# A change to a kernel

A Trainium2 kernel in Tile. Each change is traced through the code before it is run; then its result is given, and at the end why.

## The reference

~~~python
import numpy as np
import jax
import jax.numpy as jnp
def _softmax(x, axis=-1):
    return jax.nn.softmax(x, axis=axis)
def _gelu(x):
    return jax.nn.gelu(x, approximate=True)
def _silu(x):
    return jax.nn.silu(x)
def _sigmoid(x):
    return jax.nn.sigmoid(x)
def _layernorm(x, axis=-1, eps=1e-05):
    m = jnp.mean(x, axis=axis, keepdims=True)
    v = jnp.var(x, axis=axis, keepdims=True)
    return (x - m) / jnp.sqrt(v + eps)
def _scatter_add(tgt, idx, src, axis=0):
    return tgt.at[idx].add(src)
def _segment_sum(src, seg, n):
    return jax.ops.segment_sum(src, seg, n)
kernel_name = 'mk_gnn_resnorm_d1_gnn_r8_e7dcf2'
def setup_inputs(seed: int=0):
    np.random.seed(seed)
    _w = jnp.asarray
    def _rec_inputs():
        import jax
        import jax.numpy as jnp
        _gk = jax.random.key(seed)
        x = -0.0008691 + 1 * jax.random.normal(jax.random.fold_in(_gk, 1), (12500, 128), jnp.float32)
        src = jax.random.randint(jax.random.fold_in(_gk, 2), (400000,), 0, 12500, jnp.int32)
        dst = jax.random.randint(jax.random.fold_in(_gk, 3), (400000,), 0, 12500, jnp.int32)
        _o = jnp.argsort(dst, stable=True)
        src = src[_o]
        dst = dst[_o]
        edge_type_2 = jax.random.randint(jax.random.fold_in(_gk, 12), (400000,), 0, 2, jnp.int32)
        return (x, src, dst, edge_type_2)
    x, src, dst, edge_type_2 = _rec_inputs()
    def _L0_gnn_setup():
        import jax, jax.numpy as jnp
        import numpy as np
        IN_DIM = 128
        OUT_DIM = 128
        N_NODES = 1250
        N_EDGES = 80000
        key = jax.random.key(seed)
        ks = jax.random.split(key, 9)
        X = jax.random.normal(ks[0], (N_NODES, IN_DIM), dtype=jnp.float32)
        edge_index = jax.random.randint(ks[1], (2, N_EDGES), 0, N_NODES, dtype=jnp.int64)
        edge_types = jax.random.randint(ks[2], (N_EDGES,), 0, 2, dtype=jnp.int64)
        s = 1.0 / np.sqrt(IN_DIM)
        W_data = jax.random.uniform(ks[3], (OUT_DIM, IN_DIM), minval=-s, maxval=s, dtype=jnp.float32)
        b_data = jax.random.uniform(ks[4], (OUT_DIM,), minval=-s, maxval=s, dtype=jnp.float32)
        W_control = jax.random.uniform(ks[5], (OUT_DIM, IN_DIM), minval=-s, maxval=s, dtype=jnp.float32)
        b_control = jax.random.uniform(ks[6], (OUT_DIM,), minval=-s, maxval=s, dtype=jnp.float32)
        W_self = jax.random.uniform(ks[7], (OUT_DIM, IN_DIM), minval=-s, maxval=s, dtype=jnp.float32)
        b_self = jax.random.uniform(ks[8], (OUT_DIM,), minval=-s, maxval=s, dtype=jnp.float32)
        return {'X': X, 'edge_index': edge_index, 'edge_types': edge_types, 'W_data': W_data, 'b_data': b_data, 'W_control': W_control, 'b_control': b_control, 'W_self': W_self, 'b_self': b_self}
    _L0_gnn_all = _L0_gnn_setup()
    _L0_gnn_in = {k: v for k, v in _L0_gnn_all.items() if k in ('W_data', 'b_data', 'W_control', 'b_control', 'W_self', 'b_self')}
    del _L0_gnn_all
    return {'x': x, 'src': src, 'dst': dst, 'edge_type_2': edge_type_2, 'L0_gnn_W_data': _L0_gnn_in['W_data'], 'L0_gnn_b_data': _L0_gnn_in['b_data'], 'L0_gnn_W_control': _L0_gnn_in['W_control'], 'L0_gnn_b_control': _L0_gnn_in['b_control'], 'L0_gnn_W_self': _L0_gnn_in['W_self'], 'L0_gnn_b_self': _L0_gnn_in['b_self']}
def reference(x, src, dst, edge_type_2, L0_gnn_W_data, L0_gnn_b_data, L0_gnn_W_control, L0_gnn_b_control, L0_gnn_W_self, L0_gnn_b_self):
    import jax
    import jax.numpy as jnp
    def _L0_gnn_ref(X, edge_index, edge_types, W_data, b_data, W_control, b_control, W_self, b_self):
        import jax, jax.numpy as jnp
        import numpy as np
        IN_DIM = 128
        OUT_DIM = 128
        N_NODES = 1250
        N_EDGES = 80000
        src, dst = (edge_index[0], edge_index[1])
        Xs = X[src]
        m_data = Xs @ W_data.T + b_data
        m_ctrl = Xs @ W_control.T + b_control
        msg = jnp.where((edge_types == 0)[:, None], m_data, m_ctrl)
        agg = jax.ops.segment_sum(msg, dst, num_segments=X.shape[0])
        out = agg + (X @ W_self.T + b_self)
        return jax.nn.relu(out)
    edge_index = jnp.stack([src, dst])
    x = _layernorm(x + _L0_gnn_ref(x, edge_index, edge_type_2, L0_gnn_W_data, L0_gnn_b_data, L0_gnn_W_control, L0_gnn_b_control, L0_gnn_W_self, L0_gnn_b_self), axis=-1)
    return x
_drawn_inputs = setup_inputs
def setup_inputs(seed=0):
    import zlib
    import numpy as np
    out = dict(_drawn_inputs(seed))
    spreads = {}
    factors = {'L0_gnn_b_self': 3.344}
    for name, (base, spread) in spreads.items():
        noise = np.random.default_rng([zlib.crc32(name.encode()), seed]).standard_normal(out[name].shape)
        drawn = base * np.exp(spread * noise) if base else spread * noise
        out[name] = jnp.asarray(drawn.astype(out[name].dtype))
    for name, factor in factors.items():
        out[name] = (out[name] * factor).astype(out[name].dtype)
    return out
~~~

## The kernel

This version passes the check below. Parts that the changes do not touch are left out, as marked.

~~~python
from contextlib import ExitStack
import concourse.bass as bass
import concourse.tile as tile
from concourse import mybir
from concourse._compat import with_exitstack
from concourse.masks import make_identity
FP = mybir.dt.float32
BF = mybir.dt.bfloat16
I32 = mybir.dt.int32
AF = mybir.ActivationFunctionType
OP = mybir.AluOpType
AX = mybir.AxisListType
PSUM = bass.MemoryType.PSUM
DRAM = bass.MemoryType.DRAM
P = 128
D = 128
N = 12500
E = 400000
NC = E // P
GC = 125
NG = NC // GC
GN = P * GC * N // E
PB = 5
PL = 25
EC = 20
CQ = EC // 4
NE = 5
NWIN = 2 * NE
LAG = 2
DPC = P * N // E
PAD = 10
PW = DPC + 2 * PAD
EW = 88
AW = PW + DPC * (PL - 1)
WMAX = max(AW, EW)
M0 = 50
R = 640
CAP = 32
NBLK = -(-N // P)
NQ = 25
NCELL = 4 * NQ
OVF = 64
TOP = 7
HOLD = 18
AHEAD = 14
ACC_ROWS = 99 * P
EPS = 1e-5
# ... lines 48 to 63 left out
):
    nc = tc.nc
    const = ctx.enter_context(tc.tile_pool(name="const", bufs=1))
    ident = const.tile([P, P], FP, name="ident")
    make_identity(nc, ident)
    eps = const.tile([P, 1], FP, name="eps")
    nc.vector.memset(eps, EPS)
    wT = const.tile([P, 3, D], FP, name="wT")
    brow = const.tile([1, 3, D], FP, name="brow")
    bad = const.tile([1, 1], I32, name="bad")
# ... lines 74 to 80 left out
def finish_rows(nc, fp, h, rows, k, eps, dest):
    st = fp.tile([P, 2, 6], FP, name="st")
    mv = fp.tile([P, 2, 2], FP, name="mv")
# ... lines 84 to 86 left out
    sd = fp.tile([P, 2], FP, name="sd")
    nc.scalar.activation(sd[:rows, :k], mv[:rows, :k, 1], AF.Sqrt, bias=eps[:rows])
    rs = fp.tile([P, 2], FP, name="rs")
    nc.vector.reciprocal(rs[:rows, :k], sd[:rows, :k])
    nm = fp.tile([P, 2], FP, name="nm")
    nc.vector.scalar_tensor_tensor(nm[:rows, :k], mv[:rows, :k, 0], -1.0, rs[:rows, :k], op0=OP.mult, op1=OP.mult)
    o = fp.tile([P, 2, D], FP, name="o")
# ... lines 94 to 97 left out
    nc.sync.dma_start(out=dest, in_=o[:rows, :k, :])
def merged(*streams):
    for _, _, u in sorted(((at, k, u) for k, us in enumerate(streams) for at, u in us), key=lambda t: t[:2]):
        u()
def evenly(units, a=0.0, b=1.0):
    return [(a + (b - a) * (k + 0.5) / len(units), u) for k, u in enumerate(units)]
def short_path(ctx, tc, const, ident, eps, wT, brow, bad, x, src, dst, etype, ws, bs, out):
    nc = tc.nc
    keep = ctx.enter_context(tc.tile_pool(name="keep", bufs=1))
    dram = ctx.enter_context(tc.tile_pool(name="dram", bufs=1, space=DRAM))
    scr = ctx.enter_context(tc.tile_pool(name="scr", bufs=3, space=DRAM))
    ld = ctx.enter_context(tc.tile_pool(name="ld", bufs=2))
    pre = ctx.enter_context(tc.tile_pool(name="pre", bufs=2))
    big = ctx.enter_context(tc.tile_pool(name="big", bufs=1))
    two = ctx.enter_context(tc.tile_pool(name="two", bufs=2))
    ps1 = ctx.enter_context(tc.tile_pool(name="ps1", bufs=1, space=PSUM))
    ps2 = ctx.enter_context(tc.tile_pool(name="ps2", bufs=2, space=PSUM))
    psg = ctx.enter_context(tc.tile_pool(name="psg", bufs=1, space=PSUM))
    def side():
        return ps1.tile([P, 512], FP, name="side")
    def windows(g):
        c = g * GC
        for i in range(NE):
            yield "p", i, c, PB
            yield "e", i, c + PB, EC
            c += PB + EC
    def sets(g):
        return NE if g % 4 == 0 else NE - 1
    def of_p(g, i):
        return PL if sets(g) < NE and i == NE - 1 else PB
    def edges(a, c, n):
        return a[c * P:(c + n) * P].rearrange("(p c) -> p c", c=n)
    rows_p = (NE - 1) * PB + PL
# ... lines 131 to 134 left out
    def load(g, kind):
        names = ("src", "dst", "typ")
        if kind == "e":
            raw[kind, g] = [ld.tile([P, NE, EC], I32, name=f"e{name}") for name in names]
            c = g * GC + starts["e"][0]
            for t, a in zip(raw[kind, g], (src, dst, etype)):
                at = a[c * P:(c + gap * (NE - 1)) * P].rearrange("(i k) -> i k", k=gap * P)[:, :EC * P]
                nc.sync.dma_start(out=t[:, :NE - 1, :], in_=at.rearrange("i (p c) -> p i c", c=EC))
                nc.sync.dma_start(out=t[:, NE - 1, :], in_=edges(a, c + gap * (NE - 1), EC))
        else:
            raw[kind, g] = [ld.tile([rows_p, P], I32, name=f"p{name}") for name in names]
            c = g * GC
            for t, a in zip(raw[kind, g], (src, dst, etype)):
                for i in range(NE):
                    b, n = c + starts["p"][i], PL if i == NE - 1 else PB
                    nc.sync.dma_start(
                        out=t[i * PB:i * PB + n, :], in_=a[b * P:(b + n) * P].rearrange("(c p) -> c p", p=P)
                    )
    first_i = {k: keep.tile([1, NG, NE], I32, name=f"first_{k}") for k in "ep"}
    def load_first(kind):
        for k, i, c, _ in windows(0):
            if k == kind:
                nc.sync.dma_start(
                    out=first_i[k][:, :, i:i + 1],
                    in_=dst.rearrange("(o g e) -> o g e", o=1, g=NG)[:, :, c * P:c * P + 1],
                )
    load_first("e")
    load(0, "e")
    load_first("p")
    near_i = keep.tile([rows_p, NG], I32, name="near_i")
    for kind, i, c, _ in windows(0):
        if kind == "p":
            n = PL if i == NE - 1 else PB
            nc.sync.dma_start(
                out=near_i[i * PB:i * PB + n, :],
                in_=dst.rearrange("(o g e) -> o g e", o=1, g=NG)[:, :, c * P].to_broadcast([n, NG]),
            )
    load(0, "p")
    early, pro = ExitStack(), ExitStack()
    parted = []
    x3 = keep.tile([P, NBLK, 3, D], BF, name="x3")
    rows3 = dram.tile([N, 3 * D], BF, name="rows3")
    step = 14
    def split_x(pool):
        tiles, units = {}, []
        pieces = [(b, min(step, NBLK - b), P) for b in range(0, NBLK, step)]
        b, m, _ = pieces.pop()
        pieces += [(b, m - 1, P), (b + m - 1, 1, N - (NBLK - 1) * P)]
        def at(t, b, m, rows):
            return t[b * P:b * P + (m - 1) * P + rows, :].rearrange("(k p) d -> p k d", p=rows)
        def fetch(b, m, rows):
            t = tiles[b] = pool.tile([P, step, D], FP, name="xt")[:rows, :m, :]
            nc.scalar.dma_start(out=t, in_=at(x, b, m, rows))
        def split(b, m, rows):
            t = tiles.pop(b)
            h, mm, lo = (x3[:rows, b:b + m, j, :] for j in range(3))
            nc.scalar.copy(h, t)
            nc.vector.tensor_sub(t, t, h)
            nc.scalar.copy(mm, t)
            parted.append(nc.vector.tensor_sub(lo, t, mm))
        def store():
            for b, m, rows in pieces:
                nc.sync.dma_start(
                    out=at(rows3, b, m, rows), in_=x3[:rows, b:b + m].rearrange("p k j d -> p k (j d)")
                )
        ahead = 4
        for p in pieces[:ahead]:
            fetch(*p)
        for k, p in enumerate(pieces):
            def unit(k=k, p=p):
                split(*p)
                if k + ahead < len(pieces):
                    fetch(*pieces[k + ahead])
            units.append(unit)
        return units, store
    split_units, store_rows = split_x(pro.enter_context(tc.tile_pool(name="pro", bufs=4)))
    tmp = early.enter_context(tc.tile_pool(name="tmp", bufs=1))
    wn = tmp.tile([P, 3, D], FP, name="wn")
    bias = keep.tile([P, 2, D], BF, name="bias")
    nc.vector.memset(bias, 0.0)
    for i, (w, b) in enumerate(zip(ws, bs)):
        nc.sync.dma_start(out=wn[:, i, :], in_=w)
        nc.sync.dma_start(out=brow[:, i, :], in_=b.rearrange("(o d) -> o d", o=1))
    def iota(shape, pattern, base, mult, name):
        t = tmp.tile([P] + shape, I32, name=name)
        nc.gpsimd.iota(t, pattern=pattern, base=base, channel_multiplier=mult)
        return t
    def table(n, base, name):
        t = keep.tile([P, n], BF, name=name)
        nc.vector.tensor_copy(t, iota([n], [[1, n]], base, 0, f"{name}_i"))
        return t
    cell_col = keep.tile([P, NCELL], BF, name="cell_col")
# ... lines 227 to 232 left out
    ident_b = keep.tile([P, P], BF, name="ident_b")
    nc.vector.tensor_copy(ident_b, ident)
    lane_f = keep.tile([P, 1], FP, name="lane_f")
    nc.vector.tensor_copy(lane_f, iota([1], [[0, 1]], 0, 1, "i3"))
    zero = keep.tile([P, 1], FP, name="zero")
    nc.vector.memset(zero, 0.0)
    start1 = keep.tile([P, 1], FP, name="start1")
# ... lines 240 to 242 left out
    left = keep.tile([P, 1], FP, name="left")
# ... lines 244 to 248 left out
    blks = [keep.tile([P, NE, 2 * EC], BF, name=f"blk{k}") for k in range(3)]
    for t in blks:
        nc.vector.memset(t, -1.0)
    slot_col = keep.tile([P, TOP, OVF], BF, name="slot_col")
    nc.vector.tensor_copy(slot_col, iota([TOP, OVF], [[-1, TOP], [1, OVF]], 0, 0, "i5"))
    om_all = keep.tile([P, TOP + 1, OVF], BF, name="om_all")
    nc.vector.memset(om_all, 0.0)
    ltri = keep.tile([P, 4, P], BF, name="ltri")
    free, own = iota([4, P], [[P // 4, 4], [1, P]], 0, 0, "i6"), iota([4], [[P // 4, 4]], 0, 1, "i7")
    own_f = tmp.tile([P, 4], FP, name="own_f")
# ... lines 259 to 263 left out
    one_col = keep.tile([P, P], BF, name="one_col")
    nc.vector.memset(one_col, 0.0)
    nc.vector.memset(one_col[:, 0:6], 1.0)
    scale = tmp.tile([1, 2, P], BF, name="scale")
    nc.vector.memset(scale[:, 0, :], 128.0)
    nc.vector.memset(scale[:, 1, :], 1.0)
    worst = keep.tile([P, 3, P], FP, name="worst")
    nc.vector.memset(worst, 0.0)
    over_n = keep.tile([P, len(each_e)], BF, name="over_n")
    halves = tmp.tile([1, 2, NG * NE], I32, name="halves")
# ... lines 274 to 277 left out
    halves_b = tmp.tile([1, 2, NG * NE], BF, name="halves_b")
# ... lines 279 to 282 left out
    node0 = keep.tile([P, NG, NE], FP, name="node0")
    nc.vector.tensor_copy(node0, fin0[:, :NG * NE].rearrange("p (g w) -> p g w", w=NE))
    def places_after(ins):
        with tc.issue_after(ins.ins):
            places_and_weights()
    def places_and_weights():
        near = raw["near"] = keep.tile([rows_p, NG], FP, name="near")
        from_i = tmp.tile([rows_p, 1], I32, name="from_i")
        from_f = tmp.tile([rows_p, 1], FP, name="from_f")
        nc.gpsimd.iota(from_i, pattern=[[0, 1]], base=-PAD, channel_multiplier=DPC)
        nc.vector.tensor_copy(from_f, from_i)
        for k in range(1, NE):
            ge = raw[f"ge{k}"] = tmp.tile([rows_p, 1], FP, name=f"ge{k}")
# ... lines 296 to 300 left out
        nc.vector.tensor_scalar(near, near_i, from_f, None, op0=OP.add)
        place = tmp.tile([1, 2, NG, NWIN], FP, name="place")
        ref = tmp.tile([1, NG, NE, 2], I32, name="ref")
        nc.gpsimd.iota(ref, pattern=[[GN, NG], [0, NE], [-PAD, 2]], base=PAD - M0, channel_multiplier=0)
        ref = ref.rearrange("o g e k -> o g (e k)")
        least = tmp.tile([1, NG, NWIN], FP, name="least")
        for i, (_, _, c, _) in enumerate(windows(0)):
            nc.vector.memset(least[:, :, i:i + 1], float(max(0, c * DPC - PAD)))
        for at, k in enumerate("pe"):
# ... lines 310 to 315 left out
        place_i = raw["place"] = keep.tile([1, NG, NWIN], I32, name="place_i")
# ... lines 317 to 323 left out
    b_parts = dram.tile([3, 3, D], BF, name="b_parts")
    def bparts():
        part = tmp.tile([1, 3, 3, D], BF, name="part")
        rest = tmp.tile([1, 3, D], FP, name="rest")
        nc.vector.tensor_copy(part[:, 0], brow)
        nc.vector.tensor_tensor(rest, brow, part[:, 0], op=OP.subtract)
        nc.vector.tensor_copy(part[:, 1], rest)
        nc.vector.tensor_tensor(part[:, 2], rest, part[:, 1], op=OP.subtract)
        nc.sync.dma_start(
            out=b_parts.rearrange("j i d -> (j i d)").rearrange("(o e) -> o e", o=1),
            in_=part.rearrange("o j i d -> o (j i d)"),
        )
    def bias_rows():
        for at in [at + k for at in range(0, P, CAP) for k in (0, 3)]:
            nc.sync.dma_start(out=bias[at:at + 3, :, :], in_=b_parts[:, 0:2, :])
        nc.sync.dma_start(out=bias[6:9, 0, :], in_=b_parts[:, 2, :])
    codes = {}
    def code_of(rel, typ, width, k, kind):
        rows, n = rel.shape
        w = worst[:rows, k, :n]
        nc.vector.scalar_tensor_tensor(w, rel, float(1 - width), w, op0=OP.add, op1=OP.max)
        nc.vector.scalar_tensor_tensor(w, rel, -1.0, w, op0=OP.mult, op1=OP.max)
        second = pre.tile([rows, n], FP, name=f"{kind}sec")
        nc.vector.tensor_scalar(second, typ, 0.0, float(width), op0=OP.not_equal, op1=OP.mult)
        code = pre.tile([rows, n], FP, name=f"{kind}code")
        nc.vector.scalar_tensor_tensor(code, rel, 1.0 if kind == "e" else 0.0, second, op0=OP.add, op1=OP.add)
        return code
    def twice(name, t):
        t2 = pre.tile(list(t.shape) + [2], BF, name=name, bufs=3)
        nc.scalar.copy(t2, t.rearrange("p (n o) -> p n o", o=1).to_broadcast(list(t2.shape)))
        return t2
    def prep_p(g):
        s, d, t = raw.pop(("p", g))
        n = rows_p
        sf = pre.tile([n, P], FP, name="psf")
        rel = pre.tile([n, P], FP, name="prel")
        def first():
            nc.vector.tensor_copy(sf, s)
            nc.vector.tensor_scalar(rel, d, raw["near"][:, g:g + 1], None, op0=OP.subtract)
            codes["n", g] = code_of(rel, t, PW, 0, "p")
        def then():
            ps = side()
            nc.tensor.transpose(ps[:, :n], sf, ident[:n, :n])
            nc.tensor.transpose(ps[:, 128:128 + n], codes.pop(("n", g)), ident[:n, :n])
            idx = pre.tile([P, n], I32, name="pidx", bufs=3)
            nc.scalar.copy(idx, ps[:, :n])
            codes["p", g] = (idx, twice("pcol2", ps[:, 128:128 + n]))
        return [first, then]
    def prep_e(g):
        s, d, t = (a.rearrange("p i c -> p (i c)") for a in raw.pop(("e", g)))
        n = NE * EC
        rel = pre.tile([P, n], FP, name="erel")
        shape = [P, NE, EC]
        nc.vector.tensor_tensor(
            rel.rearrange("p (i c) -> p i c", c=EC), d.rearrange("p (i c) -> p i c", c=EC),
            node0[:, g].rearrange("p (i o) -> p i o", o=1).to_broadcast(shape), op=OP.subtract,
        )
        code = code_of(rel, t, EW, 1, "e")
        parts = pre.tile([P, 2, n], I32, name="parts")
        nc.vector.tensor_single_scalar(parts[:, 0, :], s, 7, op=OP.logical_shift_right)
        nc.vector.tensor_single_scalar(parts[:, 1, :], s, 127, op=OP.bitwise_and)
        blk = blks[g % 3]
        nc.scalar.copy(blk[:, :, EC:], parts[:, 0, :].rearrange("p (i c) -> p i c", c=EC))
        pk = pre.tile([P, n], FP, name="pk")
        nc.vector.scalar_tensor_tensor(pk, s, 256.0, code, op0=OP.mult, op1=OP.add)
        vals2 = pre.tile([P, n, 2, 2], BF, name="vals2", bufs=3)
        for v, val in enumerate((parts[:, 1, :], code)):
            nc.scalar.copy(vals2[:, :, v, :], val.rearrange("p (n o) -> p n o", o=1).to_broadcast([P, n, 2]))
        codes["e", g] = (blk, twice("blk2", parts[:, 0, :]), vals2, pk)
    slots, placed = {}, []
    def select(sel, col, code2):
        rows, n, width = sel.shape
        shape = [rows, n, width // 2, 2]
        nc.vector.tensor_tensor(
            sel.rearrange("p n (w t) -> p n w t", t=2),
            col[:rows].rearrange("p (o w t) -> p o w t", o=1, t=2).to_broadcast(shape),
            code2.rearrange("p n (o t) -> p n o t", o=1).to_broadcast(shape),
            op=OP.is_equal,
        )
        return sel
    def spare_slots(w, at):
# ... lines 405 to 407 left out
        def over_before():
            nc.tensor.matmul(
                at["ahead"][:, 500:501], ltri[:, 0, :], over_n[:, w:w + 1], start=True, stop=True, skip_group_check=True
            )
        def over_matrix():
            s["om"] = om_all.rearrange("p k o -> p (k o)")
            nc.vector.tensor_scalar(om_all[:, :TOP], slot_col, at["ahead"][:, 500:501], None, op0=OP.is_equal)
        def turn():
            for k in range(TOP):
                nc.tensor.matmul(
                    at["rk"][:, 504:507], s["om"][:, k * OVF:k * OVF + P], s["bits"][:, :, k],
                    start=(k == 0), stop=(k == TOP - 1), skip_group_check=True,
                )
        def keep():
            code = s["code"][:OVF, NQ - 1:NQ]
            nc.scalar.copy(code, at["rk"][:OVF, 506:507].rearrange("p (n o) -> p n o", o=1).to_broadcast(list(code.shape)))
            part = two.tile([OVF, 2], FP, name="part")
            nc.scalar.copy(part, at["rk"][:OVF, 504:506])
            idx = two.tile([OVF, 1], I32, name="idx")
            nc.scalar.activation(idx, part[:, 0:1], AF.Identity, bias=part[:, 1:2], scale=128.0)
            s["idx"] = idx
        return [over_before, over_matrix, turn, keep]
    def give_slots(w):
# ... lines 431 to 434 left out
        def behind():
            return tc.issue_after(placed[0].ins) if w > 1 else ExitStack()
        def block_matrix():
            O = s["held"] = two.tile([P, EC * NCELL], BF, name="O")
            s["O"] = O.rearrange("p (c j) -> p c j", j=NCELL)
            select(s["O"], cell_col, blk2)
        def same_lane():
            eq = big.tile([P, EC, EC], BF, name="eq")
            shape = [P, EC, EC // 2, 2]
            run = bass.AP(tensor=blk.tensor, offset=blk.offset, ap=[blk.ap[0], [1, EC], [2, EC // 2], [1, 2]])
            with behind():
                nc.vector.tensor_tensor(
                    eq.rearrange("p a (b t) -> p a b t", t=2),
                    blk2.rearrange("p a (o t) -> p a o t", o=1).to_broadcast(shape),
                    run,
                    op=OP.is_equal,
                )
            s["eq"] = eq
        def fours():
            h = s["prod"] = big.tile([P, EC, NCELL], BF, name="prod")
            with behind():
                nc.vector.tensor_add(h[:, :2 * CQ], s["O"][:, :2 * CQ], s["O"][:, 2 * CQ:])
            nc.vector.tensor_add(h[:, 2 * CQ:3 * CQ], h[:, :CQ], h[:, CQ:2 * CQ])
        def before():
            s["ahead"] = side()
            cols = s["ahead"][:, :CQ * NCELL].rearrange("p (c j) -> p c j", j=NCELL)
            for a in range(4):
                cells = slice(a * NQ, (a + 1) * NQ)
                nc.tensor.matmul(
                    cols[:, :, cells], ltri[:, a, :], s["prod"][:, 2 * CQ:3 * CQ, cells],
                    start=(a == 0), stop=(a == 3), skip_group_check=True,
                )
            spares = s["spares"] = spare_slots(w - 1, s)
            spares[0]()
        def ranks():
            ahead = two.tile([P, NCELL], BF, name="ahead")
# ... lines 471 to 483 left out
            found = two.tile([P, EC], FP, name="found")
            nc.vector.tensor_reduce(found, half[:, :, :26], AX.X, OP.add)
            rank = s["rank"] = two.tile([P, EC, 2], BF, name="rank")
            nc.vector.tensor_copy(rank, found.rearrange("p (c o) -> p c o", o=1).to_broadcast([P, EC, 2]))
        def over():
            key = two.tile([P, EC], FP, name="key")
            nc.vector.scalar_tensor_tensor(key, s["rank"][:, :, 0], CAP - 0.5, pk, op0=OP.is_ge, op1=OP.mult)
            top = two.tile([P, 8], FP, name="top")
            nc.vector.max(top, key)
            full = two.tile([P, 8], FP, name="full")
# ... lines 494 to 496 left out
            top_i = two.tile([P, 8], I32, name="top_i")
            nc.vector.tensor_copy(top_i, top)
            bits = two.tile([P, 3, 8], I32, name="bits")
# ... lines 500 to 504 left out
            s["bits"] = two.tile([P, 3, 8], BF, name="bits_b")
            nc.scalar.copy(s["bits"], bits)
        def rank_matrix():
            rm = select(big.tile([P, EC, CAP], BF, name="rm"), rank_col, s["rank"])
            rv = s["rv"] = two.tile([P, EC, 2, CAP], BF, name="rv")
            shape = [P, EC, 2, CAP // 2, 2]
            placed[:] = [nc.vector.tensor_tensor(
                rv.rearrange("p c v (r t) -> p c v r t", t=2),
                rm.rearrange("p c (o r t) -> p c o r t", o=1, t=2).to_broadcast(shape),
                vals2.rearrange("p c v (o t) -> p c v o t", o=1).to_broadcast(shape),
                op=OP.mult,
            )]
        def put():
            s["rk"] = side()
            for c in range(EC):
                m = P if c < EC - 1 else NCELL
                nc.tensor.matmul(
                    s["rk"][:m, :2 * CAP], s["held"][:, c * NCELL:c * NCELL + m], s["rv"][:, c].rearrange("p v r -> p (v r)"),
                    start=(c == 0), stop=(c == EC - 1), skip_group_check=True,
                )
        def spread():
            cell = s["cell"] = two.tile([P, 2 * CAP], BF, name="cell")
            nc.scalar.copy(cell, s["rk"][:, :2 * CAP])
            there = scr.tile([NCELL, CAP], BF, name="there")
            nc.sync.dma_start(out=there[:, :], in_=cell[:NCELL, :CAP])
            pick = s["pick"] = two.tile([P, NCELL, CAP], BF, name="pick")
            nc.sync.dma_start(
                out=pick.rearrange("p j r -> p (j r)"),
                in_=there.rearrange("(o j) r -> o (j r)", o=1).to_broadcast([P, NCELL * CAP]),
            )
        def turn_codes():
            for a in range(4):
                nc.tensor.matmul(
                    s["rk"][CAP * a:CAP * (a + 1), 100:100 + NQ], s["cell"][:, CAP:], ident_b[:, a * NQ:(a + 1) * NQ],
                    start=True, stop=True, skip_group_check=True,
                )
        def keep_codes():
            s["spares"][2]()
            rk = s["rk"]
            code = s["code"] = two.tile([P, NQ, 2], BF, name="code")
            at = rk[:, 100:100 + NQ].rearrange("p (n o) -> p n o", o=1)
            nc.scalar.copy(code, at.to_broadcast(list(code.shape)))
            s["spares"][3]()
        s["tiled"] = {4: [put, spread], 5: [turn_codes, keep_codes]}
        return s, [(0.58, block_matrix), (0.6, fours), (0.66, same_lane)], [
            (0.1, before), (0.31, ranks), (0.33, lambda: s["spares"][1]()), (0.35, rank_matrix), (0.75, over),
        ]
    def pick_matrix(w):
        def half(a, b):
            t = slots[w]["pick"][:, a:b].rearrange("p j r -> p (j r)")
            with tc.issue_after(placed[0].ins):
                nc.vector.tensor_scalar(t, t, lane_f, None, op0=OP.is_equal)
        return [(0.6, lambda: half(0, NCELL))]
    acc, added, parts_in = {}, [], {}
    def sums():
        return ps2.tile([P, 512], FP, name="sums")
    def cells_of(ps, width, k):
        return ps[:, k * 2 * width:(k + 1) * 2 * width]
    def add_rows(out, msg, sel, start, stop):
        for j in range(3):
            last = nc.tensor.matmul(
                out, msg[:, j * D:(j + 1) * D], sel, start=(start and j == 0), stop=stop, skip_group_check=True
            )
        return last
    lap = R - GN
    acc_start = dram.tile([P, 4, R], FP, name="acc_start")
    def begin_acc(g):
        if g not in acc:
            acc[g] = fp.tile([P, 4, R], FP, name="acc")
# ... lines 574 to 586 left out
    def pass_on(g):
        assert parts_in[g] == NE + sets(g)
        if g + 1 < NG:
            begin_acc(g + 1)
            added.append(nc.vector.tensor_add(acc[g + 1][:, :, :lap], acc[g + 1][:, :, :lap], acc[g][:, :, GN:]))
    def accumulate(g, i, ps, wide, width):
        begin_acc(g)
        parts_in[g] = parts_in.get(g, 0) + 1
        with tc.issue_after(added[-2].ins) if len(added) > 1 else ExitStack():
            at = nc.vector.value_load(raw["place"][0:1, g, i:i + 1], min_val=0, max_val=R - WMAX)
        win = acc[g][:, :, bass.ds(at, width)]
        added.append(nc.vector.tensor_add(win, win, ps[:, :4 * wide].rearrange("p (a w) -> p a w", w=wide)[:, :, :width]))
    to_fetch = [(g, i, c) for g in range(NG) for i in range(NE) for c in range(of_p(g, i))]
    fetched, due, spare = [], [], []
    def fetch():
        g, i, c = to_fetch.pop(0)
        msg = mp.tile([P, 3 * D], BF, name="msg")
        at = i * PB + c
        fetched.append(msg)
        return nc.gpsimd.indirect_dma_start(
            out=msg, out_offset=None, in_=rows3[:, :],
            in_offset=bass.IndirectOffsetOnAxis(ap=codes["p", g][0][:, at:at + 1], axis=0),
        )
    def paced(now, gate):
        if spare:
            gather = spare.pop()()
        elif to_fetch and due[len(due) - len(to_fetch)] <= now:
            gather = fetch()
        else:
            return
        tc.add_manual_dep(
            gather.ins, gate.ins.name,
            mybir.DependencyInfo(mybir.DependencyClass.Sync, mybir.DependencyReason.DATA), reason="paced",
        )
    def gathered(g, i):
        n = of_p(g, i)
        s = {}
        def choose():
            sel = sp.tile([P, PL, 2 * PW], BF, name="psel")[:, :n]
            s["sel"] = select(sel, near_col, codes["p", g][1][:, i * PB:i * PB + n])
        def chunk(c):
            s["msg"] = fetched.pop(0)
            if c == 0:
                s["ps"] = sums()
# ... lines 631 to 639 left out
        return evenly([lambda c=c: chunk(c) for c in range(n)])
    def spare_rows(w):
        msg = slots[w]["last"] = two.tile([P, 3 * D], BF, name="last")
        return nc.gpsimd.indirect_dma_start(
            out=msg[:OVF, :], out_offset=None, in_=rows3[:, :],
            in_offset=bass.IndirectOffsetOnAxis(ap=slots[w]["idx"], axis=0),
        )
    def picked(w, tiled, ending, before):
# ... lines 648 to 651 left out
        def choose(q0, n):
            sel = select(sp.tile([P, 10, 2 * EW], BF, name="esel")[:, :n], code_col, slots[w]["code"][:, q0:q0 + n])
            for k in range(n):
                s["sel"][q0 + k] = sel[:, k]
        def pick(ps, q, a0=0):
            for a in range(a0, 4):
                last = nc.tensor.matmul(
                    ps[CAP * a:CAP * (a + 1), :], slots[w]["pick"][:, a * NQ + q, :],
                    x3[:, 4 * q + a - a0].rearrange("p j d -> p (j d)"), start=True, stop=True, skip_group_check=True,
                )
            return last
        def rows(q, n, room, half=False):
            ps = psg.tile([P, room, 512], FP, name=f"got{room}")
            msg = two.tile([P, room, 3 * D], BF, name=f"emsg{room}")
            for k in range(n):
                last = pick(ps[:, k, :3 * D], q + k)
                s["msg"][q + k] = msg[:, k, :]
            if half:
                last = pick(ps[:, n, :3 * D], NQ - 1, 2)
            nc.scalar.copy(msg[:, :n], ps[:, :n, :3 * D])
            if half:
                nc.scalar.copy(s["msg"][NQ - 1][OVF:, :], ps[OVF:, n, :3 * D])
            return last
        def count(q):
            if q == 0:
                s["ps"] = sums()
            nc.tensor.matmul(
                cells_of(s["ps"], EW, 1)[CAP * (q % 4):CAP * (q % 4 + 1), :], one_col[:, :CAP], s["sel"][q],
                start=(q < 4), stop=(q + 4 >= NQ), skip_group_check=True,
            )
        def add(q0, q1):
            done = [
                add_rows(cells_of(s["ps"], EW, 0), s["msg"].pop(q), s["sel"][q], False, q == NQ - 1)
                for q in range(q0, q1)
            ]
            return done[len(done) // 2 - 1], done[-1]
        def unit(t):
            if t == 1 and w > 0:
                spare.append(lambda: spare_rows(w))
            if t == 3:
                assert not spare
                s["msg"][NQ - 1] = slots[w]["last"]
            paced(w + (t + 0.5) / turns, rows(bounds[t], 2, 2))
            gate = rows(bounds[t] + 2, bounds[t + 1] - bounds[t] - 2, 3, t == 3)
            if t == 0:
                choose(0, 10)
                gates = ending() or [gate]
            if t == 1:
                choose(10, 9)
            if t == 3:
                choose(19, NQ - 19)
            if t > 0:
                for q in range(bounds[t - 1], bounds[t]):
                    count(q)
            if t == 1 and before:
                before()
            if t > 0:
                gates = add(bounds[t - 1], bounds[t])
            paced(w + (t + 1) / turns, gates[0])
            if t == 2:
                paced(w + (t + 1) / turns, gates[-1])
            for u in tiled.get(t, []):
                u()
        def end():
            for q in range(bounds[turns - 1], NQ):
                count(q)
            early, *more = tiled.get(turns, [lambda: None])
            early()
            gates = add(bounds[turns - 1], NQ)
            for u in more:
                u()
            accumulate(g, 2 * i + 1, s["ps"], EW, EW)
            return gates
        return evenly([lambda t=t: unit(t) for t in range(turns)]), end
    soon = {NE - 2: (0, 1, 2), NE - 1: (3, 4)}
    assert (starts["p"][NE - 1]) * DPC - PAD >= 3 * (P - 3)
    def finish(g, ks):
        full = P - 3
        tiles = []
        for k in ks:
            a, b = min(k * full, GN), min(k * full + full, GN + M0)
            a = M0 if g == 0 and k == 0 else a
            tiles.append((g * GN - M0 + a, a, b - a))
        return finish_batch(g, tiles)
    def finish_batch(g, tiles):
# ... lines 737 to 739 left out
        def begin():
            s["xs"] = fp.tile([P, 4, D], FP, name="xs")
            for i, (_, _, rows) in enumerate(tiles):
                if rows < full:
                    nc.vector.memset(s["xs"][:, i, :], 1.0)
            for i, (n, _, rows) in enumerate(tiles):
                nc.sync.dma_start(out=s["xs"][:rows, i, :], in_=x[n:n + rows, :])
        def counts():
            a, b = tiles[0][1], tiles[-1][1] + tiles[-1][2]
            cnt = fp.tile([P, 2, 512], BF, name="cnt", bufs=1)
            s["cnt"] = cnt[:, :, :b - a]
            nc.scalar.copy(s["cnt"], acc[g][:, 2:4, a:b])
            nc.vector.scalar_tensor_tensor(
                s["cnt"], s["cnt"], left, acc[g][:, 2:4, a:b], op0=OP.mult, op1=OP.add
            )
        def turn():
            ps = side()
            s["xT"] = fp.tile([P, 512], FP, name="xT", bufs=1)
            for i, (_, _, rows) in enumerate(tiles):
                nc.tensor.transpose(ps[:, i * P:i * P + rows], s["xs"][:rows, i, :], ident[:rows, :rows])
            for i, (_, _, rows) in enumerate(tiles):
                nc.scalar.copy(s["xT"][:, i * P:i * P + rows], ps[:, i * P:i * P + rows])
        def product(i):
            if i == 0:
                s["ph"] = side()
            _, c, rows = tiles[i]
            terms = [(s["xT"][:, i * P:i * P + rows], wT[:, 2, :])]
            terms += [(acc[g][:, t, c:c + rows], wT[:, t, :]) for t in range(2)]
            at = c - tiles[0][1]
            terms += [(s["cnt"][:, t, at:at + rows], bias[:, t, :]) for t in range(2)]
            for j, (left, right) in enumerate(terms):
                nc.tensor.matmul(
                    s["ph"][:rows, i * D:(i + 1) * D], left, right, start=(j == 0), stop=(j == len(terms) - 1)
                )
        def norm():
            h = s["h"] = fp.tile([P, 4, D], FP, name="h")
            st = fp.tile([P, 4, 6], FP, name="st")
            mv = s["mv"] = fp.tile([P, 4, 2], FP, name="mv")
# ... lines 778 to 786 left out
        def write():
            h, mv = s["h"], s["mv"]
            rows = full
            sd = fp.tile([P, 4], FP, name="sd")
            nc.scalar.activation(sd[:rows, :k], mv[:rows, :k, 1], AF.Sqrt, bias=eps[:rows])
            rs = fp.tile([P, 4], FP, name="rs")
            nc.vector.reciprocal(rs[:rows, :k], sd[:rows, :k])
            nm = fp.tile([P, 4], FP, name="nm")
# ... lines 795 to 804 left out
    begun = {}
    def last_spares():
        at = {"ahead": side()}
        s = spare_slots(pairs - 1, at)
        def turn():
            at["rk"] = side()
            s[2]()
        return {5: [lambda: None, turn, s[3]]}, [(0.1, s[0]), (0.33, s[1])]
    def check_all():
        far = keep.tile([P, 5], FP, name="far")
# ... lines 815 to 819 left out
        nc.vector.tensor_reduce(far[:, 4:5], pf[:, :pairs], AX.X, OP.max)
        nc.vector.tensor_scalar(far[:, 4:5], far[:, 4:5], float(OVF), None, op0=OP.subtract)
        nc.vector.tensor_single_scalar(far, far, 0.0, op=OP.is_gt)
        nc.tensor.transpose(pf[:5, 128:128 + P], far, ident)
        most4 = keep.tile([5, 1], FP, name="most4")
        nc.vector.tensor_reduce(most4, pf[:5, 128:128 + P], AX.X, OP.max)
        nc.tensor.transpose(pf[:1, 256:261], most4, ident[:5, :5])
        one_i = keep.tile([1, 1], FP, name="one_i")
        nc.vector.tensor_reduce(one_i, pf[:1, 256:261], AX.X, OP.max)
        nc.vector.tensor_copy(bad, one_i)
    def begin_slots(w):
        slots[w], a, b = give_slots(w)
        begun[w] = b
        return [u for _, u in a]
    def all_slots(w):
        units = begin_slots(w) + [u for _, u in begun.pop(w)]
        return units + [u for t in sorted(slots[w]["tiled"]) for u in slots[w]["tiled"][t]]
    split_units.pop(0)()
    prep_e(0)
    merged([(1.5, lambda: places_after(parted[2]))], evenly(all_slots(0) + all_slots(1)), evenly(split_units))
    bparts()
    early.close()
    pro.close()
    mp = ctx.enter_context(tc.tile_pool(name="msg", bufs=HOLD))
    sp = ctx.enter_context(tc.tile_pool(name="sel", bufs=2))
    fp = ctx.enter_context(tc.tile_pool(name="fin", bufs=2))
    merged(pick_matrix(0))
    for u in begin_slots(2):
        u()
    store_rows()
    spare_rows(0)
    bias_rows()
    load(1, "e")
    load(1, "p")
    for u in prep_p(0):
        u()
    chunks, closed, rest = {}, {}, []
    total = sum(of_p(g, i) for g in range(NG) for i in range(NE))
    n = 0
    for p in range(NG * NE):
        for _, u in gathered(*divmod(p, NE)):
            at = LAG + (n + 0.5) * (pairs - LAG) / total
            chunks.setdefault(int(at), []).append((at % 1, u))
            due.append(at)
            n += 1
        closed.setdefault(int(at), []).append(p)
    due[:] = [(LAG - 0.1) * (k + 0.5) / AHEAD for k in range(AHEAD)] + due[:-AHEAD]
    def ending():
        pass
    for w in range(pairs):
        g, i = each_e[w]
        more = []
        if i == 1 and g + 1 < NG:
            more.append((0.1, lambda: prep_e(g + 1)))
        if i == 1 and g + 1 < NG:
            more += evenly(prep_p(g + 1), 0.1, 0.7)
        if i == 3 and g + 2 < NG:
            load(g + 2, "e")
            load(g + 2, "p")
        tiled, begin = {}, []
        if w + 2 < pairs:
            tiled, begin = slots[w + 2]["tiled"], begun.pop(w + 2)
        elif w + 2 == pairs:
            tiled, begin = last_spares()
        if w + 3 < pairs:
            more += [(0.55, lambda: [u() for u in begin_slots(w + 3)])]
        if w + 1 == pairs:
            closes = [at for at, _ in chunks[w]][-1 - of_p(NG - 1, NE - 1)]
            (xs, *most), (xs2, cnt2, turn2, *last) = (finish(NG - 1, soon[i]) for i in (NE - 2, NE - 1))
            more += [(0.05, xs), (0.06, xs2), (0.98, turn2), (0.3, check_all)] + evenly(most, closes + 0.01, 0.97)
        units, ending = picked(w, tiled, ending, begin.pop(0)[1] if begin else None)
        merged(
            chunks.pop(w, []),
            units,
            begin,
            pick_matrix(w + 1) if w + 1 < pairs else [],
            more,
            evenly(rest, 0.1),
        )
        slots.pop(w)
        rest = []
        for p in closed.pop(w, []):
            gp, ip = divmod(p, NE)
            if ip == NE - 1:
                rest.append(lambda gp=gp: pass_on(gp))
                if gp < NG - 1:
                    rest += finish(gp, range(4))
                if gp + 2 < NG:
                    rest.append(lambda gp=gp: begin_acc(gp + 2))
    ending()
    for u in rest + [cnt2] + last:
        u()
def long_path(ctx, tc, ident, eps, wT, brow, x, src, dst, etype, out):
    nc = tc.nc
    dram = ctx.enter_context(tc.tile_pool(name="dram", bufs=1, space=DRAM))
    lc = ctx.enter_context(tc.tile_pool(name="lconst", bufs=1))
    lw = ctx.enter_context(tc.tile_pool(name="lwork", bufs=3))
    lps = ctx.enter_context(tc.tile_pool(name="lps", bufs=1, space=PSUM))
    blocks = [(t, min(2, N // P - t), P) for t in range(0, N // P, 2)] + [(N // P, 1, N % P)]
    table = dram.tile([2 * N, D], FP, name="table")
    acc = dram.tile([ACC_ROWS, D], FP, name="acc")
    zeros = lc.tile([P, 33 * D], FP, name="zeros")
# ... lines 922 to 925 left out
    ones = lc.tile([1, P], FP, name="lones")
    nc.vector.memset(ones, 1.0)
    before = lc.tile([P, P], FP, name="before")
# ... lines 929 to 932 left out
    spare_i = lc.tile([P, 1], I32, name="spare_i")
    nc.gpsimd.iota(spare_i, pattern=[[0, 1]], base=N, channel_multiplier=1)
    spare = lc.tile([P, 1], FP, name="spare")
    nc.vector.tensor_copy(spare, spare_i)
    def rows_T(t, k, rows):
        xt = lw.tile([P, 2, D], FP, name="lx")
        n0, nn = t * P, (k - 1) * P + rows
        nc.scalar.dma_start(out=xt[:rows, :k, :], in_=x[n0:n0 + nn, :].rearrange("(k p) d -> p k d", p=rows))
        pT = lps.tile([P, 2, P], FP, name="lpT")
        for i in range(k):
            nc.tensor.transpose(pT[:, i, :rows], xt[:rows, i, :], ident[:rows, :rows])
        xT = lw.tile([P, 2, P], FP, name="lxT")
        nc.scalar.copy(xT[:, :k, :rows], pT[:, :k, :rows])
        return xt, xT
    table2 = table.rearrange("(n t) d -> n (t d)", t=2)
    for t, k, rows in blocks:
        n0, nn = t * P, (k - 1) * P + rows
        _, xT = rows_T(t, k, rows)
        y = lw.tile([P, 2, 2 * D], FP, name="y")
        for i in range(k):
            pY = lps.tile([P, 2 * D], FP, name="pY")
# ... lines 954 to 957 left out
    def column(a, c):
        t = lw.tile([P, 1], I32, name="col_i")
        nc.sync.dma_start(out=t, in_=a.rearrange("(c p o) -> c p o", p=P, o=1)[bass.ds(c, 1)].rearrange("c p o -> p (c o)"))
        f = lw.tile([P, 1], FP, name="col_f")
        return t, f
    with tc.For_i(0, NC, 1) as c:
# ... lines 964 to 967 left out
        row = lw.tile([P, 1], I32, name="row")
# ... lines 969 to 971 left out
        away = lw.tile([P, 1], FP, name="away")
        nc.vector.tensor_sub(away, spare, d_f)
        msg = lw.tile([P, D], FP, name="lmsg")
# ... lines 975 to 977 left out
        pd = lps.tile([P, P], FP, name="pd")
        nc.tensor.transpose(pd, d_f.to_broadcast([P, P]), ident)
        same = lw.tile([P, P], FP, name="same")
        nc.vector.tensor_scalar(same, pd, d_f, None, op0=OP.is_equal)
        prior = lw.tile([P, P], FP, name="prior")
        nc.vector.tensor_mul(prior, same, before)
        dup = lw.tile([P, 1], FP, name="dup")
        nc.vector.tensor_reduce(dup, prior, AX.X, OP.max)
        to = lw.tile([P, 1], I32, name="to")
        nc.vector.tensor_scalar(to, dup, away, d_f, op0=OP.mult, op1=OP.add)
        pm = lps.tile([P, D], FP, name="pm")
        nc.tensor.matmul(pm, same, msg, start=True, stop=True)
        old = lw.tile([P, D], FP, name="old")
# ... lines 991 to 997 left out
    for t, k, rows in blocks:
        n0, nn = t * P, (k - 1) * P + rows
        at = lambda a: a[n0:n0 + nn, :].rearrange("(k p) d -> p k d", p=rows)
        xt, xT = rows_T(t, k, rows)
        s = lw.tile([P, 2, D], FP, name="s")
        nc.sync.dma_start(out=s[:rows, :k, :], in_=at(acc))
        ph = lps.tile([P, 2, D], FP, name="lph")
# ... lines 1005 to 1008 left out
        h = lw.tile([P, 2, D], FP, name="h")
# ... lines 1010 to 1013 left out
_INS = [
# ... lines 1015 to 1017 left out
def kernel(**inputs):
# ... lines 1019 to 1023 left out
    for name in _INS:
        a = _np.ascontiguousarray(inputs[name])
        arrays[f"in_{name}_dram"] = a
        args.append(
            nc.dram_tensor(f"in_{name}_dram", a.shape, mybir.dt.from_np(a.dtype), kind="ExternalInput").ap()
        )
    args.append(nc.dram_tensor("out_0_dram", (N, D), FP, kind="ExternalOutput").ap())
# ... lines 1031 to 1035 left out
~~~

## The check

Each version is built for the chip and then run in the instruction-level simulator with its race detector on. The run must end, and the outputs must be finite and agree with the reference within bounds. A version can fail by a data race, a semaphore race, a deadlock, NaN or inf, wrong values, a read of memory that it has not written, or a refusal by the build. The simulator fills memory that was never written with NaN and refuses most reads of bytes that still belong to an earlier tile. Tile gives a tile its slot at its first write; tiles of one tag take their slots in the order in which the code first writes them, while other ready work may be reordered; a deadlock over slots is found when the kernel is built. The race detector takes semaphore waits and drains, with what follows from them, as order. Queue order serves between TensorE's matmuls and transposes, except in the row-tile case below; on another engine it does not order a compute instruction's write after an earlier compute instruction's read, whatever the distance. It also counts as data races, when nothing orders them, two engines on one PSUM bank and 32-partition quadrant, reads included; two matmuls from different row tiles of one tiling mode into one bank and quadrant; and two Pool instructions in which different Q7 cores both read or both write the same 16 partitions, the cores being counted from each operand's start partition. A wait on an engine's compute instruction covers its earlier compute instructions. Most reads of SBUF or PSUM bytes last written under another tensor's name are refused, padding included.

## Change 1, to the kernel above

~~~diff
--- before.py
+++ after.py
@@ -160,16 +160,6 @@
                 )
     load_first("e")
     load(0, "e")
-    load_first("p")
-    near_i = keep.tile([rows_p, NG], I32, name="near_i")
-    for kind, i, c, _ in windows(0):
-        if kind == "p":
-            n = PL if i == NE - 1 else PB
-            nc.sync.dma_start(
-                out=near_i[i * PB:i * PB + n, :],
-                in_=dst.rearrange("(o g e) -> o g e", o=1, g=NG)[:, :, c * P].to_broadcast([n, NG]),
-            )
-    load(0, "p")
     early, pro = ExitStack(), ExitStack()
     parted = []
     x3 = keep.tile([P, NBLK, 3, D], BF, name="x3")
@@ -184,30 +174,40 @@
             return t[b * P:b * P + (m - 1) * P + rows, :].rearrange("(k p) d -> p k d", p=rows)
         def fetch(b, m, rows):
             t = tiles[b] = pool.tile([P, step, D], FP, name="xt")[:rows, :m, :]
-            nc.scalar.dma_start(out=t, in_=at(x, b, m, rows))
+            nc.sync.dma_start(out=t, in_=at(x, b, m, rows))
         def split(b, m, rows):
-            t = tiles.pop(b)
             h, mm, lo = (x3[:rows, b:b + m, j, :] for j in range(3))
-            nc.scalar.copy(h, t)
-            nc.vector.tensor_sub(t, t, h)
-            nc.scalar.copy(mm, t)
-            parted.append(nc.vector.tensor_sub(lo, t, mm))
-        def store():
-            for b, m, rows in pieces:
+            def upper():
+                t = tiles[b]
+                nc.scalar.copy(h, t)
+                nc.vector.tensor_sub(t, t, h)
+            def lower():
+                t = tiles.pop(b)
+                nc.scalar.copy(mm, t)
+                parted.append(nc.vector.tensor_sub(lo, t, mm))
+                if more:
+                    fetch(*more.pop(0))
                 nc.sync.dma_start(
                     out=at(rows3, b, m, rows), in_=x3[:rows, b:b + m].rearrange("p k j d -> p k (j d)")
                 )
-        ahead = 4
-        for p in pieces[:ahead]:
+            return [upper, lower]
+        held = 4
+        more = pieces[held:]
+        for p in pieces[:held]:
             fetch(*p)
-        for k, p in enumerate(pieces):
-            def unit(k=k, p=p):
-                split(*p)
-                if k + ahead < len(pieces):
-                    fetch(*pieces[k + ahead])
-            units.append(unit)
-        return units, store
-    split_units, store_rows = split_x(pro.enter_context(tc.tile_pool(name="pro", bufs=4)))
+        return [split(*p) for p in pieces]
+    sp = ctx.enter_context(tc.tile_pool(name="sel", bufs=2))
+    split_units = split_x(pro.enter_context(tc.tile_pool(name="pro", bufs=4)))
+    load_first("p")
+    near_i = keep.tile([rows_p, NG], I32, name="near_i")
+    for kind, i, c, _ in windows(0):
+        if kind == "p":
+            n = PL if i == NE - 1 else PB
+            nc.sync.dma_start(
+                out=near_i[i * PB:i * PB + n, :],
+                in_=dst.rearrange("(o g e) -> o g e", o=1, g=NG)[:, :, c * P].to_broadcast([n, NG]),
+            )
+    load(0, "p")
     tmp = early.enter_context(tc.tile_pool(name="tmp", bufs=1))
     wn = tmp.tile([P, 3, D], FP, name="wn")
     bias = keep.tile([P, 2, D], BF, name="bias")
@@ -526,9 +526,10 @@
             cell = s["cell"] = two.tile([P, 2 * CAP], BF, name="cell")
             nc.scalar.copy(cell, s["rk"][:, :2 * CAP])
             there = scr.tile([NCELL, CAP], BF, name="there")
-            nc.sync.dma_start(out=there[:, :], in_=cell[:NCELL, :CAP])
+            queue = nc.scalar if w < 3 else nc.sync
+            queue.dma_start(out=there[:, :], in_=cell[:NCELL, :CAP])
             pick = s["pick"] = two.tile([P, NCELL, CAP], BF, name="pick")
-            nc.sync.dma_start(
+            queue.dma_start(
                 out=pick.rearrange("p j r -> p (j r)"),
                 in_=there.rearrange("(o j) r -> o (j r)", o=1).to_broadcast([P, NCELL * CAP]),
             )
@@ -608,6 +609,8 @@
             in_offset=bass.IndirectOffsetOnAxis(ap=codes["p", g][0][:, at:at + 1], axis=0),
         )
     def paced(now, gate):
+        if mp is None:
+            return
         if spare:
             gather = spare.pop()()
         elif to_fetch and due[len(due) - len(to_fetch)] <= now:
@@ -834,25 +837,33 @@
     def all_slots(w):
         units = begin_slots(w) + [u for _, u in begun.pop(w)]
         return units + [u for t in sorted(slots[w]["tiled"]) for u in slots[w]["tiled"][t]]
-    split_units.pop(0)()
     prep_e(0)
-    merged([(1.5, lambda: places_after(parted[2]))], evenly(all_slots(0) + all_slots(1)), evenly(split_units))
-    bparts()
+    (a0, b0), (a1, b1), (a2, b2), (a3, b3), *late = split_units
+    lead = [begin_slots(k) + [u for _, u in begun.pop(k)] for k in range(2)]
+    def rest_of(w):
+        return [u for t in sorted(slots[w]["tiled"]) for u in slots[w]["tiled"][t]]
+    (o, f, e, ahead0, r, m, v, k), (o1, f1, e1, ahead1, r1, m1, v1, k1) = lead
+    for u in [o, f, e, ahead0, a0, b0, r, m, v] + rest_of(0):
+        u()
+    with tc.issue_after(placed[0].ins):
+        for u in [a1, b1, k, a2, b2, o1, f1, e1, ahead1, a3, b3]:
+            u()
+        places_after(parted[2])
+    merged(pick_matrix(0))
+    for u in [r1, m1, v1] + rest_of(1) + [k1]:
+        u()
+    with tc.issue_after(placed[0].ins):
+        bparts()
     early.close()
-    pro.close()
-    mp = ctx.enter_context(tc.tile_pool(name="msg", bufs=HOLD))
-    sp = ctx.enter_context(tc.tile_pool(name="sel", bufs=2))
-    fp = ctx.enter_context(tc.tile_pool(name="fin", bufs=2))
-    merged(pick_matrix(0))
     for u in begin_slots(2):
         u()
-    store_rows()
     spare_rows(0)
-    bias_rows()
-    load(1, "e")
-    load(1, "p")
-    for u in prep_p(0):
-        u()
+    with tc.issue_after(placed[0].ins):
+        bias_rows()
+        load(1, "e")
+        load(1, "p")
+        for u in prep_p(0):
+            u()
     chunks, closed, rest = {}, {}, []
     total = sum(of_p(g, i) for g in range(NG) for i in range(NE))
     n = 0
@@ -866,11 +877,17 @@
     due[:] = [(LAG - 0.1) * (k + 0.5) / AHEAD for k in range(AHEAD)] + due[:-AHEAD]
     def ending():
         pass
+    def later(prep, g):
+        with tc.issue_after(placed[0].ins) if g == 1 else ExitStack():
+            prep(g)
+    mp = fp = None
     for w in range(pairs):
         g, i = each_e[w]
         more = []
         if i == 1 and g + 1 < NG:
-            more.append((0.1, lambda: prep_e(g + 1)))
+            more.append((0.1, lambda: later(prep_e, g + 1)))
+        if w == 0:
+            more += evenly([u for pair in late for u in pair], 0.0, 0.75)
         if i == 1 and g + 1 < NG:
             more += evenly(prep_p(g + 1), 0.1, 0.7)
         if i == 3 and g + 2 < NG:
@@ -897,6 +914,10 @@
             evenly(rest, 0.1),
         )
         slots.pop(w)
+        if w == 0:
+            pro.close()
+            mp = ctx.enter_context(tc.tile_pool(name="msg", bufs=HOLD))
+            fp = ctx.enter_context(tc.tile_pool(name="fin", bufs=2))
         rest = []
         for p in closed.pop(w, []):
             gp, ip = divmod(p, NE)
~~~

### Trace

1. The diff in order.
   - `load_first("p")`, `near_i` and `load(0, "p")` move below the x split; same bytes.
   - `fetch` moves from `nc.scalar` to `nc.sync`. `split` becomes the pair `upper`/`lower`, and `lower` also fetches the next piece and stores its own rows to `rows3`. `store` disappears.
   - `sp` opens before `pro`.
   - `spread` uses the scalar queue for `w < 3`.
   - `paced` returns while `mp is None`.
   - The prologue is unrolled by hand. Four split pairs run there and `late` goes to window 0. `store_rows()` is gone, while `spare_rows(0)` stays.
   - `later` wraps `prep_e`. `pro.close()`, `mp` and `fp` move to the end of window 0.

2. Pieces. NBLK = ceil(12500/128) = 98 and step = 14. The starts are 0, 14, ..., 84. The last is popped and becomes (84, 13, 128) and (97, 1, 84). This gives eight pieces at 0, 14, 28, 42, 56, 70, 84 and 97, so eight `[upper, lower]` pairs. `(a0, b0), ..., (a3, b3), *late` takes 0 to 55; `late` holds blocks 56 to 97, in four pairs. Unpacking fits.

3. Do the slots of `xt` cycle? `held = 4` with bufs=4. `lower` of piece 0 pops its tile and then fetches piece 4, whose first write needs piece 0's last reader, traced just before it. Pieces 5, 6 and 7 follow the same way. Nothing waits on something later. `pro` closes after window 0, when all eight pairs have been run. `tmp` was opened above `pro` and is closed first, so nesting holds.

4. Does the unpacked `lead` match? `begin_slots` returns block_matrix, fours and same_lane; the second list is before, ranks, spares[1], rank_matrix and over. That is eight names each. `over(0)` (`k`) runs before `before(1)` (`ahead1`) and before `rest_of(1)`, which reads `s["bits"]` through `turn`. `placed` is filled by `v` before `placed[0]` is named. Order is sound on the printed lines; parts of give_slots and spare_slots are left out.

5. Is `mp` or `fp` used while None? `fetch` is guarded in `paced`. `spare` is filled only for `w > 0`. `accumulate` for window 0 is called by `end`, which runs as `ending()` in window 1's t = 0, after `fp` opens. Chunks start at LAG = 2. In window 0 `rest` is empty. No use of None.

6. `spread` on `nc.scalar`: SBUF to DRAM, then a DRAM broadcast to SBUF, both plain, and the Trainium skill lists plain DMAs as HWDGE from SP or ACT. Tile makes the second wait on `there`. This closes.

7. Space. `sp` now coexists with `pro` and `tmp`. DPC = 4 and PW = 24, so psel is 25·48·2 = 2400 B and esel is 10·176·2 = 3520 B, two each: 11840 B. `pro` is 4·14·128·4 = 28672 B. The total cannot be formed because many tiles are left out; no finding.

8. Who writes `rows3` before its readers? The old code called `store_rows()` and then `spare_rows(0)`. Now the writer is `lower`: `nc.sync.dma_start(out=at(rows3, b, m, rows), ...)`. Before `spare_rows(0)` only b0 to b3 have been traced, so rows 0 to 56·128−1 = 7167 are written. Rows 7168 to 12499 are stored by `late`, inside `for w in range(pairs)` at w = 0. The question is whether the gather touches those rows.

9. `spare_rows(0)` gathers `rows3[:, :]` by `slots[0]["idx"]`, 64 indices. `idx` is formed in spare_slots' `keep` as 128·block + lane of edges whose rank reached CAP: `key` is kept where rank >= 31.5. A window has 20·128 = 2560 edges over 98 blocks, about 26 a cell, against CAP = 32. With a spread of about 5, the excess is about 0.3 a cell, so roughly 30 edges in all. Sources are uniform over 12500, so about 43% of them, a dozen or so, lie at row 7168 or above. A draw with none there is practically excluded.

10. Could Tile delay the gather? Dependencies follow traced order. The gather is traced before the late stores, so it waits for the four earlier ones, and the late stores become writes after this read. The order is enforced, and it is the wrong one. The manual deps on `gather.ins` exist only in `paced`, which does not handle this call. So on every schedule the gather fetches rows that hold no data yet, from a `dram` tile with bufs=1 that no other printed line writes.

11. Is the result used? `slots[0]["last"]` becomes `s["msg"][NQ - 1]` at t == 3, and `add` multiplies it by `sel`. Only rows from OVF up are overwritten by `nc.scalar.copy(s["msg"][NQ - 1][OVF:, :], ...)`. NaN in the first 64 rows would reach `sums`, then `acc` and the output. The read itself comes first.

12. `x3` in window 0. `late` is spread as eight units over 0.0 to 0.75, the last at 0.75·7.5/8 = 0.703. The `tiled` keys 4 and 5, with 5 used by `end`, suggest turns = 5 (the line itself is left out), so unit t = 3 sits at 0.7. With `half` it reads `x3` at blocks 96 and 97. The last `lower`, which writes mm and lo of block 97, would be traced after that read: a second read before its write, by 0.003. Blocks 56 and up for earlier turns are in time: piece 56's `lower` is at 0.141, 70's at 0.328 and 84's at 0.516. Whether something prefills block 97 is in left-out lines.

13. `paced` gathers begin in window 1, after all eight stores have been traced, so the ordinary `msg` gathers read complete rows. `bias_rows`, the loads and `prep_p(0)` only gain ordering on the vector engine.

14. Weighing. Pools, slots, lead order and the queue change hold on the printed lines. The certain fault is `spare_rows(0)` reading `rows3` rows 7168 and up before any store to them. The possible second one is block 97 of `x3` in window 0. The first is a read of memory not yet written, and it comes earlier. The forecast is a read of never-written memory; if the simulator lets the NaN fill through, it would show as NaN instead.

Verdict before the run: it reads memory that it has not written, or goes out of bounds (chance of passing: 4 in 100).

### Result

The version produced NaN or inf.

~~~text
NonfiniteError: rows3_113 has 1536 nan elements, 6.25% of the runs that the gather moves
~~~

## Trying a fix

Steps 8 to 10 found this: `spare_rows(0)` gathers from `rows3` before `late` stores rows 7168 and up. The message's 1536 elements are 4 rows of 3·128; 64 gathered rows hold 24576, hence 6.25%. Step 12's `x3` order, block 97 read at 0.7 before 0.703, needs mending too.

~~~diff
--- before.py
+++ after.py
@@ -858,5 +858,4 @@
     for u in begin_slots(2):
         u()
-    spare_rows(0)
     with tc.issue_after(placed[0].ins):
         bias_rows()
@@ -888,5 +887,6 @@
             more.append((0.1, lambda: later(prep_e, g + 1)))
         if w == 0:
-            more += evenly([u for pair in late for u in pair], 0.0, 0.75)
+            more += evenly([u for pair in late for u in pair], 0.0, 0.5)
+            more.append((0.55, lambda: spare_rows(0)))
         if i == 1 and g + 1 < NG:
             more += evenly(prep_p(g + 1), 0.1, 0.7)
~~~

The last `lower` now comes at 0.5·7.5/8 = 0.469, so every store to `rows3` and every write of `x3` is traced before the gather at 0.55, and both before t = 3 at 0.7, if `turns` is 5 as is likely. `slots[0]["idx"]` still holds its slot then. No pool grows. The risk is a different fault that the early stop hid, in the new prologue order or in the pools opened after window 0. Chance of passing: 77 in 100.

The patched version passed the check.

The run confirms that no NaN is left once the gather follows the late stores; the patched version was not run on a chip. The patch cures the fault. It gives up the gather's early issue, and `late` has a shorter stretch of window 0. The cause states "block 97 read at 0.7 before 0.703" as fact, though it rests on the left-out `turns`; the forecast says "likely". No run tested the 0.5 bound alone.

## Why change 1 failed

The rule comes from the code: a gather may read only rows whose stores were traced earlier, since Tile makes a later store wait for the gather's read. Before the change `store_rows()` over all pieces, just ahead of `spare_rows(0)`, gave that order. A chip would be harmed too: it would multiply whatever DRAM held into the sums (not run).

The trace in hindsight. The result came out as NaN, which step 14 gave as the alternative to the read it forecast. Steps 8 and 10 decided it. Step 9's "a dozen or so" is too high: the message fits four such indices. Its "roughly 30 edges in all" is an estimate that the message does not test. Step 12's second doubt rests on left-out lines; if turn 3 sits at 0.7, the last `lower` at 0.703 came too late, and the patched version has it at 0.5·7.5/8 = 0.469. No run shows that fault in the failing version.

To carry over. When one bulk store to DRAM is split into per-piece stores and some pieces move later, check for every read of that tensor, a gather by index included, that all the rows it may take have been stored by the place where the read is written.
